# A change to a kernel

A Trainium2 kernel in raw Bass. Each change is traced through the code before it is run; then its result is given, and at the end why.

## The inputs

From the reference program:

~~~python
kernel_name = 'mk_conv_preact_d2_conv_nchw256_r4_c5e8cd'
~~~

The reference program's inputs, by name, type and shape:

~~~text
x: float32 [32, 64, 28, 28]
L0_conv_w1: float32 [256, 64, 3, 3]
L0_conv_bn1_scale: float32 [256]
L0_conv_bn1_bias: float32 [256]
L0_conv_bn1_mean: float32 [256]
L0_conv_bn1_var: float32 [256]
L0_conv_w2: float32 [256, 64, 3, 3]
L0_conv_bn2_scale: float32 [256]
L0_conv_bn2_bias: float32 [256]
L0_conv_bn2_mean: float32 [256]
L0_conv_bn2_var: float32 [256]
L0_conv_lambdas: float32 [4]
L1_conv_masks: float32 [8, 128, 128]
L1_conv_conv_w: float32 [1, 3, 7, 7]
L1_conv_in_gamma: float32 [64]
L1_conv_in_beta: float32 [64]
~~~

## The kernel

This version passes the check below. Parts that the changes do not touch are left out, as marked.

~~~python
from contextlib import ExitStack
import numpy as np
import concourse.bass as bass
from concourse import mybir
ALU = mybir.AluOpType
ACT = mybir.ActivationFunctionType
AX_X = mybir.AxisListType.X
F32 = mybir.dt.float32
BF16 = mybir.dt.bfloat16
F16 = mybir.dt.float16
P = 128
B, C, H, W = 32, 64, 28, 28
HW = H * W
HALF = HW // 2
RH = H // 2
NT = B // 2
G = 4
PW = W + 2
PAD = (H + 2) * PW
PADX = PAD + 32
KS = 5
CH = 4
CP = CH * W
NJ = H // CH
MB, MH, MW = 8, 128, 128
KW = 7
NCH = 3
EPS = 1e-5
ROUND = 1.5 * 2.0 ** 23
SHIFT = 2.0 ** 11
SELECTED = 5.0
K_ID = 0
K_MEAN = K_ID + P
K_PAIR = K_MEAN + 2
K_FOLD = K_PAIR + P
K_SEL = K_FOLD + P
K_RH = K_SEL + 64
K_RW = K_RH + H
K_SCALE = K_RW + CH * CP
K_N = K_SCALE + 1
Q_SCALE, Q_BIAS, Q_MEAN, Q_VAR, Q_LAM, Q_GAMMA, Q_BETA, Q_N = 0, 4, 8, 12, 16, 18, 19, 20
LAST_SKEW = 9
STEPS = NT + LAST_SKEW + 1
class Pair:
    def __init__(self, h, off):
        self.known = isinstance(h, int)
        self.t = h * 2 + off if off else h * 2
        self.half = h + off // 2 if off // 2 else h
        self.par = off % 2
    def runs(self):
        return not self.known or 0 <= self.t < NT
def wait(eng, sem, count):
    if isinstance(count, int) and count <= 0:
        return
    eng.wait_ge(sem, count)
UNITS = ["c1_0", "c1_1", "y", "c1_2", "c1_3", "c2_0", "c2_1"]
SKEW = {"c1": 2, "y": 4, "c2": 3}
def unit_slot(par, name):
    return (len(UNITS) * par + UNITS.index(name)) % 3
def unit_before(step_known, k, par, name):
# ... lines 61 to 71 left out
        if step_known and not 0 <= k - back - SKEW[other.split("_")[0]] < NT:
            continue
        return back, other
def run_steps(eng, first_loop, step):
    for k in range(first_loop):
        step(k // 2, k % 2)
    with eng.Fori(first_loop // 2, NT // 2) as h:
        step(h, 0)
        step(h, 1)
    for k in range(NT, STEPS):
        step(k // 2, k % 2)
def build(nc, x, w1, w2, par, masks, att_w, cst, sel, out):
    x_v = x.rearrange("(t i) c h w -> t (i c) (h w)", i=2)
    out_v = out.rearrange("(t i) c h w -> t (i c) (h w)", i=2)
    m_dram = nc.dram_tensor("mask_rows", (B, HW), F32, kind="Internal").ap()
    a_dram = nc.dram_tensor("attention_rows", (B, HW), F32, kind="Internal").ap()
# ... lines 88 to 90 left out
    with ctx:
        def sb(name, shape, dt):
            return ctx.enter_context(nc.sbuf_tensor(name, shape, dt))
        def sem(name):
            return ctx.enter_context(nc.semaphore(name))
        X = sb("X", [P, NT, HW], F32)
        U = sb("U", [P, 2, PADX], BF16)
        R = sb("R", [P, 2, 2, 2, PAD], BF16)
        relu = sb("relu", [P, 2, HW], BF16)
        S2 = sb("S2", [P, 2, 2, 2, PAD], BF16)
        RD = sb("RD", [P, 2, 2, 2, HW], F16)
        acc0 = sb("acc0", [P, 2, HW], F32)
# ... lines 103 to 135 left out
        cs = sb("cs", [P, K_N], F32)
# ... lines 137 to 143 left out
        shf = sb("shf", [P, 4], F32)
# ... lines 145 to 152 left out
        mfull = sb("mfull", [MH, MB, MW], F32)
        mh = sb("mh", [MW, MB, H], F32)
        mhw = sb("mhw", [CP, MB + 2, NJ], F32)
        mlo = sb("mlo", [CP, MB, NJ], F32)
        mT = sb("mT", [CP, B, NJ], F32)
        mR = sb("mR", [CP, 2, CP], F32)
        w1f = o[:, :, :].rearrange("p a n -> p (a n)")[:, 0:KS * 2 * P]
        w2f = fin[:, :, :].rearrange("p a n -> p (a n)")[:, 0:2 * 9 * 64]
        big = [ctx.enter_context(nc.psum_tensor(f"big{i}", [P, 2, 512], F32)) for i in range(3)]
        small = [ctx.enter_context(nc.psum_tensor(f"small{i}", [P, 512], F32)) for i in range(2)]
# ... lines 163 to 165 left out
        w1_signs, w2_signs, w2_ready = sem("w1_signs"), sem("w2_signs"), sem("w2_ready")
        cleared, prep, prep_pow, bn1_ready = sem("cleared"), sem("prep"), sem("prep_pow"), sem("bn1_ready")
        mix_ready, beta_ready, beta_sum = sem("mix_ready"), sem("beta_ready"), sem("beta_sum")
        mask_h, mask_hs, mask_hw, mask_mix, mask_turned, mask_rows = (
            sem(n) for n in ("mask_h", "mask_hs", "mask_hw", "mask_mix", "mask_turned", "mask_rows"))
# ... lines 171 to 177 left out
        var1, var2, var3 = sem("var1"), sem("var2"), sem("var3")
# ... lines 179 to 183 left out
        conv1_done, relu_done, gated = sem("conv1_done"), sem("relu_done"), sem("gated")
# ... lines 185 to 187 left out
        u_ready, diag_ready, turned, maxed, pooled = (
            sem(n) for n in ("u_ready", "diag_ready", "turned", "maxed", "pooled"))
# ... lines 190 to 206 left out
        def _(sp):
            def load_x(a):
                if not a.runs():
                    return
                waits_apart(sp, a, (x_in[a.par], a.half * 16))
                sp.dma_start(X[:, a.t, :], x_v[a.t]).then_inc(x_in[a.par], 16)
# ... lines 213 to 230 left out
            def load_mask_rows(a):
                if a.par == 0 or not a.runs():
                    return
                waits_apart(sp, a, (att_masked, a.half))
                sp.dma_start(mask_r[:, :], m_group[a.half])\
                  .then_inc(mask_r_in, 16)
            def store_attention(a):
                if a.par == 0 or not a.runs():
                    return
                waits_apart(sp, a, (att_masked, a.half + 1))
                sp.dma_start(a_group[a.half], att_m[:, :]).then_inc(att_stored, 16)
            def load_attention(a):
                if not a.runs():
                    return
                waits_apart(sp, a, (att_stored, (a.half + 1) * 16), (o_ready, a.t - 1))
                for i in range(2):
                    sp.dma_start(att_b[64 * i:64 * i + 64, a.par, :],
                                 a_dram[a.t * 2 + i].partition_broadcast(64)).then_inc(att_bc[a.par], 16)
            def store_out(a):
                if not a.runs():
                    return
                waits_apart(sp, a, (fin_added, a.t + 1))
                sp.dma_start(out_v[a.t], fin[:, a.par, :]).then_inc(stored[a.par], 16)
            def step(h, j):
                if not (isinstance(h, int) and h == 0):
                    load_x(Pair(h, j))
                if Pair(h, j - 8).par == 0:
                    load_attention(Pair(h, j - 8))
                    load_attention(Pair(h, j - 7))
                load_mask(Pair(h, j - 3))
                load_mask_rows(Pair(h, j - 6))
                store_out(Pair(h, j - 10))
                spread_signs(Pair(h, j - 1))
                store_attention(Pair(h, j - 6))
            sp.dma_start(w1f, w1).then_inc(w1_in, 16)
            load_x(Pair(0, 0))
            sp.dma_start(cs[:, :], cst).then_inc(cst_in, 16)
            load_x(Pair(0, 1))
            sp.dma_start(w2f, w2).then_inc(w2_in, 16)
            for k in range(3):
                step(k // 2, k % 2)
            for g in range(2):
                sp.wait_ge(mask_rows, g + 1)
                sp.dma_start(m_dram.rearrange("(g b) (j n) -> g (b j) n", g=2, n=CP)[g], mR[:, g, :])\
                  .then_inc(mask_stored, 16)
            sp.wait_ge(mask_stored, 32)
            for k in range(3, 12):
                step(k // 2, k % 2)
            with sp.Fori(12 // 2, NT // 2) as h:
                step(h, 0)
                step(h, 1)
            for k in range(NT, STEPS + 1):
                step(k // 2, k % 2)
            for i in range(2):
                sp.wait_ge(stored[i], NT // 2 * 16)
        @block.gpsimd
        def _(pool):
            pool.memset(mhalf[:, :], -0.5).then_inc(half_ready, 1)
            pool.memset(U[:, :, :], 0.0).then_inc(cleared, 1)
            pool.memset(S2[:, :, :, :, :], 0.0).then_inc(cleared, 1)
            pool.memset(red[:, :, :, :], 0.0).then_inc(cleared, 1)
            pool.wait_ge(half_ready, 1)
# ... lines 293 to 296 left out
            def power1(a):
                if a.runs():
                    pool.wait_ge(var1, a.t + 1)
                    wait(pool, acc0_ready, a.t - 1)
                    pool.tensor_tensor(r1[:, a.par:a.par + 1], ve1[:, a.par:a.par + 1], mhalf[:, 0:1],
                                       ALU.pow).then_inc(rstd1, 1)
# ... lines 303 to 314 left out
            def mask_column(a):
                if not a.runs():
                    return
                wait(pool, mask_mix, 8)
                wait(pool, att_done, a.half)
                pool.tensor_copy(red[:, 2, 1:NJ + 1, 2 * a.par:2 * a.par + 2].rearrange("p j b -> p b j"),
                                 mT[:, bass.ds(a.t * 2, 2), :])\
                    .then_inc(mask_col, 1)
            def mask_attention(a):
                if a.par == 0 or not a.runs():
                    return
                pool.wait_ge(sigm, a.half + 1)
                pool.wait_ge(mask_r_in, (a.half + 1) * 16)
                wait(pool, att_stored, a.half * 16)
                pool.tensor_tensor(att_m[:, :], att_s[:, :], mask_r[:, :], ALU.mult).then_inc(att_masked, 1)
            def power3(a):
                if a.runs():
                    pool.wait_ge(var3, a.t + 1)
                    wait(pool, affine3, a.t - 1)
                    pool.tensor_tensor(r3[:, a.par:a.par + 1], ve3[:, a.par:a.par + 1], mhalf[:, 0:1],
                                       ALU.pow).then_inc(rstd3, 1)
            def last_sum(a):
                if a.runs():
                    pool.wait_ge(fin_relu, a.t + 1)
                    pool.tensor_tensor(fin[:, a.par, :], fin[:, a.par, :], X[:, a.t, :], ALU.add)\
                        .then_inc(fin_added, 1)
            def step(h, j):
                mask_attention(Pair(h, j - 6))
                power1(Pair(h, j - 1))
                last_sum(Pair(h, j - 10))
                mask_column(Pair(h, j - 5))
                power3(Pair(h, j - 9))
                power2(Pair(h, j - 4))
            for k in range(12):
                step(k // 2, k % 2)
            with pool.Fori(12 // 2, NT // 2) as h:
                step(h, 0)
                step(h, 1)
            for k in range(NT, STEPS + 1):
                step(k // 2, k % 2)
        @block.scalar
        def _(act):
            act.dma_start(prm[:, :], par).then_inc(par_in, 16)
            act.dma_start(mfull[:, :, :], masks.rearrange("b h w -> h b w")).then_inc(mask_in, 16)
            act.dma_start(selz[:, :, :], sel).then_inc(att_in, 16)
            act.dma_start(atw[:, :], att_w).then_inc(att_in, 16)
            act.wait_ge(w1_in, 16)
            act.activation(w1s[:, :, :].rearrange("p k o -> p (k o)"), w1f, ACT.Sign).then_inc(w1_signs, 1)
            def sign_x(a):
                if not a.runs():
                    return
                wait(act, cleared, 1)
                act.wait_ge(mean1, a.t + 1)
                wait(act, spread[a.par], a.half * 64)
                act.activation(U[:, a.par, PW + 1:PW + 1 + H * PW].rearrange("p (h w) -> p h w", w=PW)[:, :, 0:W],
                               X[:, a.t, :].rearrange("p (h w) -> p h w", w=W), ACT.Sign,
                               bias=nm1[:, a.par:a.par + 1]).then_inc(signed, 1)
            def relu_unit(a, n):
                if not a.runs():
                    return
                act.wait_ge(conv1_done, a.t * 4 + n + 1)
                wait(act, gated, a.t * 4 + (n - 1) if n != 1 else a.t * 4)
                q = n % 2
                act.activation(relu[:, n % 2, :].rearrange("p (a n) -> p a n", a=2),
                               big[unit_slot((a.par + SKEW["c1"]) % 2, f"c1_{n}")][:, :, 0:HALF], ACT.Relu,
                               bias=shf[:, q:q + 1], scale=inv[:, q:q + 1]).then_inc(relu_done, 1)
            def start_sum(a):
                if not a.runs():
                    return
                act.wait_ge(bias1, a.t + 1)
                wait(act, y_added, a.t - 1)
                act.activation(acc0[:, a.par, :], X[:, a.t, :], ACT.Identity, bias=b1[:, a.par:a.par + 1],
                               scale=r1[:, a.par:a.par + 1]).then_inc(acc0_ready, 1)
            def sigmoid(a):
                if a.par == 0 or not a.runs():
                    return
                act.wait_ge(att_done, a.half + 1)
                wait(act, att_masked, a.half)
                act.activation(att_s[:, :], small[1][0:4 * NJ, 0:CP], ACT.Sigmoid).then_inc(sigm, 1)
            def last_relu(a):
                if not a.runs():
                    return
                act.wait_ge(affine3, a.t + 1)
                wait(act, stored[a.par], a.half * 16)
                act.activation(fin[:, a.par, :], o[:, a.par, :], ACT.Relu, bias=bi3[:, a.par:a.par + 1],
                               scale=sc3[:, a.par:a.par + 1]).then_inc(fin_relu, 1)
            def step(h, j):
                sigmoid(Pair(h, j - 6))
                relu_unit(Pair(h, j - 2), 0)
                sign_x(Pair(h, j - 1))
                relu_unit(Pair(h, j - 2), 1)
                start_sum(Pair(h, j - 3))
                relu_unit(Pair(h, j - 2), 2)
                relu_unit(Pair(h, j - 2), 3)
                last_relu(Pair(h, j - 9))
            for k in range(2):
                step(0, k)
            act.wait_ge(w2_in, 16)
            act.activation(w2s[:, :, :, :].rearrange("p q t o -> p (q t o)"), w2f, ACT.Sign).then_inc(w2_signs, 1)
            act.wait_ge(bn1_ready, 1)
            for k in range(2, 12):
                step(k // 2, k % 2)
            with act.Fori(12 // 2, NT // 2) as h:
                step(h, 0)
                step(h, 1)
            for k in range(NT, STEPS):
                step(k // 2, k % 2)
        @block.vector
        def _(dve):
# ... lines 424 to 428 left out
            def stats_x(a):
                if not a.runs():
                    return
                waits_apart(dve, a, (x_in[a.par], (a.half + 1) * 16), (local1, a.t), (group1, a.t - 1),
                            (var1, a.t - 1))
                stats_of(a, 0, X[:, a.t, :], stats1, local1, mv1)
# ... lines 435 to 443 left out
            def terms1(a):
                if not a.runs():
                    return
                wait(dve, signed, a.t - 1)
                wait(dve, rstd1, a.t - 1)
                wait(dve, bias1, a.t - 1)
                wait(dve, var1, a.t)
                group_terms(a, mv1, nm1[:, a.par:a.par + 1], small[1], group1, mean1, steps1, ve1, var1)
            def make_bias1(a):
                if not a.runs():
                    return
                dve.wait_ge(rstd1, a.t + 1)
                if a.known and a.t == 0:
                    dve.wait_ge(beta_ready, 1)
                wait(dve, acc0_ready, a.t - 1)
                dve.scalar_tensor_tensor(b1[:, a.par:a.par + 1], nm1[:, a.par:a.par + 1],
                                         r1[:, a.par:a.par + 1], beta[:, :], ALU.mult, ALU.add)\
                   .then_inc(bias1, 1)
            def gate(a, n):
                if not a.runs():
                    return
                dve.wait_ge(relu_done, a.t * 4 + n + 1)
                wait(dve, conv2_done, a.t * 2 - 2)
                i, q = n // 2, n % 2
                dst = S2[:, a.par, i, q, PW + 1:PW + 1 + (H - 1) * PW + W]
                dst = bass.AP(dst.tensor, dst.offset, [list(dst.ap[0]), [PW, H], [1, W]])
                dve.tensor_scalar(dst, relu[:, n % 2, :].rearrange("p (h w) -> p h w", w=W), 0.0, None,
                                  ALU.is_gt).then_inc(gated, 1)
            def split_sums(a, i):
                if not a.runs():
                    return
                dve.wait_ge(conv2_done, a.t * 2 + i + 1)
                wait(dve, y_done, a.t - 1)
                v = big[unit_slot((a.par + SKEW["c2"]) % 2, f"c2_{i}")][:, :, 0:HALF]
                whole = RD[:, a.par, i, 0, :].rearrange("p (a n) -> p a n", a=2)
                dve.tensor_scalar(whole, v, ROUND, ROUND, ALU.add, ALU.subtract).then_inc(rounded, 1)
                dve.wait_ge(rounded, a.t * 2 + i + 1)
                dve.tensor_tensor(RD[:, a.par, i, 1, :].rearrange("p (a n) -> p a n", a=2), whole, v,
                                  ALU.subtract).then_inc(split, 1)
# ... lines 483 to 497 left out
            def terms2(a):
                if not a.runs():
                    return
                wait(dve, var2, a.t)
                wait(dve, rstd2, a.t - 1)
                group_terms(a, mv2, nm2[:, bass.ds(a.t, 1)], small[0], group2, mean2, steps2, ve2, var2)
            def make_u(a):
                if not a.runs():
                    return
                dve.wait_ge(mask_bc[a.par], (a.half + 1) * 32)
                wait(dve, turned, a.t * 3 - 3)
                dve.scalar_tensor_tensor(u[:, a.par, :], X[:, a.t, :], nm2[:, bass.ds(a.t, 1)],
                                         mask_b[:, a.par, :], ALU.add, ALU.mult).then_inc(u_ready, 1)
            def reduce_chunks(a, n):
                if not a.runs():
                    return
                dve.wait_ge(turned, a.t * 3 + n + 1)
                wait(dve, att_done, a.half)
                j0, nj = 3 * n, min(3, NJ - 3 * n)
                ps = small[n % 2][0:CP, 0:nj * (P + 2)].rearrange("p (j m) -> p j m", m=P + 2)
                dst = [red[:, c, 1 + j0:1 + j0 + nj, 2 * a.par:2 * a.par + 2] for c in range(2)]
                dve.tensor_reduce(dst[1], ps[:, :, 0:P].rearrange("p j (i c) -> p j i c", i=2), AX_X, ALU.max)\
                   .then_inc(maxed, 1)
                dve.tensor_copy(dst[0], ps[:, :, P:P + 2]).then_inc(pooled, 1)
            def attend(a):
                if not a.runs():
                    return
# ... lines 525 to 536 left out
            def affine(a):
                if not a.runs():
                    return
                dve.wait_ge(rstd3, a.t + 1)
                dve.tensor_scalar(sc3[:, a.par:a.par + 1], r3[:, a.par:a.par + 1], r2[:, bass.ds(a.t, 1)],
                                  g5[:, 0:1], ALU.mult, ALU.mult).then_inc(steps3, 1)
                dve.wait_ge(steps3, a.t * 3 + 3)
                dve.scalar_tensor_tensor(bi3[:, a.par:a.par + 1], mv3[:, a.par, 0:1], sc3[:, a.par:a.par + 1],
                                         g5[:, 1:2], ALU.mult, ALU.subtract, reverse1=True)\
                   .then_inc(affine3, 1)
            def step(h, j):
                gate(Pair(h, j - 2), 0)
                split_sums(Pair(h, j - 4), 1)
                terms1(Pair(h, j - 1))
                make_bias1(Pair(h, j - 2))
                gate(Pair(h, j - 2), 1)
                finish_block(Pair(h, j - 4))
                reduce_chunks(Pair(h, j - 5), 0)
                gate(Pair(h, j - 2), 2)
                reduce_chunks(Pair(h, j - 5), 1)
                gate(Pair(h, j - 2), 3)
                reduce_chunks(Pair(h, j - 5), 2)
                stats_x(Pair(h, j))
                attend(Pair(h, j - 9))
                split_sums(Pair(h, j - 3), 0)
                terms2(Pair(h, j - 4))
                affine(Pair(h, j - 9))
                make_u(Pair(h, j - 4))
            n_prep = [0]
            def link(ins):
                n_prep[0] += 1
                ins.then_inc(prep, 1)
                dve.wait_ge(prep, n_prep[0])
            def scales():
# ... lines 571 to 574 left out
                link(dve.tensor_tensor(tmp[:, :], prm[:, Q_MEAN:Q_MEAN + 4], inv[:, :], ALU.mult))
                dve.tensor_tensor(shf[:, :], prm[:, Q_BIAS:Q_BIAS + 4], tmp[:, :], ALU.subtract)\
                   .then_inc(bn1_ready, 1)
                dve.wait_ge(bn1_ready, 1)
                link(dve.tensor_tensor(kap[:, :], shf[:, 2:4], prm[:, Q_LAM:Q_LAM + 2], ALU.mult))
                dve.tensor_tensor(kaps[:, :], kap[:, 0:1], kap[:, 1:2], ALU.add).then_inc(beta_sum, 1)
                link(dve.tensor_tensor(alpha[:, 0:1], inv[:, 3:4], prm[:, Q_LAM + 1:Q_LAM + 2], ALU.mult))
# ... lines 582 to 589 left out
            def mix_weights():
# ... lines 591 to 595 left out
                dve.wait_ge(beta_sum, 2)
                dve.tensor_copy(beta[:, :], small[0][:, 0:1]).then_inc(beta_ready, 1)
            def scale_w2():
                dve.wait_ge(w2_signs, 1)
                dve.tensor_scalar(w2t[:, :, :, :].rearrange("p q t o -> p (q t o)"),
                                  w2s[:, :, :, :].rearrange("p q t o -> p (q t o)"),
                                  cs[:, K_SCALE:K_SCALE + 1], None, ALU.mult).then_inc(w2_ready, 1)
            def mask_work():
                dve.wait_ge(mask_h, 1)
                dve.tensor_copy(mh[:, :, :].rearrange("p b h -> p (b h)"), big[2][:, 0, 0:MB * H])\
                   .then_inc(mask_hs, 1)
                dve.wait_ge(mask_hw, 1)
                ps = big[2][0:CP, 1, 0:MB * NJ].rearrange("p (b j) -> p b j", j=NJ)
                dve.tensor_copy(mhw[:, 1:MB + 1, :], ps).then_inc(mask_hs, 1)
                dve.tensor_copy(mhw[:, 0, :], ps[:, 0, :]).then_inc(mask_hs, 1)
                dve.tensor_copy(mhw[:, MB + 1, :], ps[:, MB - 1, :]).then_inc(mask_hs, 1)
                dve.wait_ge(mask_hs, 4)
                n_r = B // MB
                m_v = mT[:, :, :].rearrange("p (b r) j -> p b r j", r=n_r)
# ... lines 615 to 621 left out
                    dve.scalar_tensor_tensor(m_v[:, :, r, :], mhw[:, lo + 1:lo + 1 + MB, :], hi_w, mlo[:, :, :],
                                             ALU.mult, ALU.add).then_inc(mask_mix, 1)
                    dve.wait_ge(mask_mix, 2 * r + 2)
                for g in range(2):
                    dve.wait_ge(mask_turned, g + 1)
                    dve.tensor_copy(mR[:, g, :], big[2][0:CP, g, 0:CP]).then_inc(mask_rows, 1)
            def band_work():
                dve.wait_ge(band_made, 1)
                n = NCH * 3 * CH
                for i in range(2):
                    dve.tensor_copy(band[:, :, RH * i:RH * (i + 1)],
                                    big[1][0:CP, i, 0:RH * n].rearrange("p (w c) -> p c w", c=n))\
                       .then_inc(band_ready, 1)
            step(0, 0)
            scales()
            step(0, 1)
            dve.wait_ge(cleared, 3)
            mix_weights()
            scale_w2()
            mask_work()
            band_work()
            for k in range(2, 12):
                step(k // 2, k % 2)
            with dve.Fori(12 // 2, NT // 2) as h:
                step(h, 0)
                step(h, 1)
            for k in range(NT, STEPS):
                step(k // 2, k % 2)
        @block.tensor
        def _(pe):
            def group_stats(a, mv, local, ps, group):
                pe.wait_ge(local, a.t + 1)
                pe.matmul(ps[:, 0:2], cs[:, K_PAIR:K_PAIR + P], mv[:, a.par, :], start=True, stop=True)\
                  .then_inc(group, 1)
            def after_sigmoid(h, off):
                b = Pair(h, off if off % 2 else off - 1)
                if b.runs():
                    pe.wait_ge(sigm, b.half + 1)
            def stats_x(a):
                if not a.runs():
                    return
                b = Pair(a.h, a.off - 5)
                if b.runs():
                    pe.wait_ge(pooled, b.t * 3 + 2)
                after_sigmoid(a.h, a.off - 5)
                wait(pe, var1, a.t)
                group_stats(a, mv1, local1, small[1], group1)
            def stats_x1(a):
                if not a.runs():
                    return
                b = Pair(a.h, a.off - 1)
                if b.runs():
                    pe.wait_ge(pooled, b.t * 3 + 3)
                group_stats(a, mv2, local2, small[0], group2)
            def free_big(name, h, j):
                known = isinstance(h, int)
# ... lines 678 to 692 left out
            def conv1(h, j, n):
# ... lines 694 to 701 left out
                for hh in range(2):
                    for s, (copy, dy, dx) in enumerate(taps):
                        mm = pe.matmul(acc[:, hh, 0:HALF], w1s[:, s, q * P:(q + 1) * P],
                                       window(RH * hh, dy, dx, R[:, a.par, i, copy, :]),
                                       start=(s == 0), stop=(s == KS - 1))
                mm.then_inc(conv1_done, 1)
            def conv2(h, j, i):
                a = Pair(h, j - SKEW["c2"])
                if not a.runs():
                    return
                free_big(f"c2_{i}", h, j)
                pe.wait_ge(gated, a.t * 4 + 2 * i + 2)
                acc = big[unit_slot(j, f"c2_{i}")]
                for hh in range(2):
                    for t in range(9):
                        for q in range(2):
                            mm = pe.matmul(acc[64 * q:64 * q + 64, hh, 0:HALF], w2t[:, q, t, :],
                                           window(RH * hh, t // 3, t % 3, S2[:, a.par, i, q, :]),
                                           start=(t == 0), stop=(t == 8))
                mm.then_inc(conv2_done, 1)
            def mix(h, j):
                a = Pair(h, j - SKEW["y"])
# ... lines 724 to 728 left out
                for hh in range(2):
                    for m in range(6):
                        for i in range(2):
                            mm = pe.matmul(acc[64 * i:64 * i + 64, hh, 0:HALF], wa[:, m // 3, m % 3, :],
                                           RD[:, a.par, i, m // 3, HALF * hh:HALF * (hh + 1)],
                                           start=(m == 0), stop=(m == 5))
                mm.then_inc(y_done, 1)
            def turn(a, n):
                if not a.runs():
                    return
                if n == 0:
                    pe.wait_ge(u_ready, a.t + 1)
                    pe.wait_ge(diag_ready, a.t + 1)
                elif n == 1:
                    after_sigmoid(a.h, a.off - 1)
                    b = Pair(a.h, a.off + 4)
                    if b.runs():
                        pe.wait_ge(var1, b.t + 1)
                else:
                    pe.wait_ge(pooled, a.t * 3 + 1)
                for j in range(3 * n, min(3 * n + 3, NJ)):
                    at = (j - 3 * n) * (P + 2)
                    mm = pe.matmul(small[n % 2][0:CP, at:at + P + 2], u[:, a.par, CP * j:CP * (j + 1)],
                                   diag[:, a.par, :], start=True, stop=True)
                mm.then_inc(turned, 1)
            def attention(a):
                if a.par == 0 or not a.runs():
                    return
                pe.wait_ge(pooled, a.t * 3 + 3)
                pe.wait_ge(mask_col, a.t + 1)
                b = Pair(a.h, a.off + 4)
                if b.runs():
                    pe.wait_ge(var1, b.t + 1)
                for m in range(9):
                    c, dj = m // 3, m % 3
                    mm = pe.matmul(small[1][0:4 * NJ, 0:CP], red[:, c, dj:dj + NJ, :].rearrange("p j b -> p (j b)"),
                                   band[:, m * CH:(m + 1) * CH, :].rearrange("p k w -> p (k w)"),
                                   start=(m == 0), stop=(m == 8))
                mm.then_inc(att_done, 1)
            def step(h, j):
                def at(skew):
                    a = Pair(h, j - skew)
                    a.h, a.off = h, j - skew
                    return a
                attention(at(6))
                conv1(h, j, 0)
                stats_x(at(1))
                conv1(h, j, 1)
                mix(h, j)
                turn(at(5), 0)
                conv1(h, j, 2)
                turn(at(5), 1)
                conv1(h, j, 3)
                turn(at(5), 2)
                conv2(h, j, 0)
                stats_x1(at(4))
                conv2(h, j, 1)
            def resize_mask():
                pe.wait_ge(mask_in, 16)
                for b in range(MB):
                    mm = pe.matmul(big[2][:, 0, b * H:(b + 1) * H], mfull[:, b, :], cs[:, K_RH:K_RH + H],
                                   start=True, stop=True)
                mm.then_inc(mask_h, 1)
            def resize_mask_w():
                pe.wait_ge(mask_hs, 1)
                for k in range(CH):
                    mm = pe.matmul(big[2][0:CP, 1, 0:MB * NJ], cs[:, K_RW + CP * k:K_RW + CP * (k + 1)],
                                   mh[:, :, k:H:CH], start=(k == 0), stop=(k == CH - 1))
                mm.then_inc(mask_hw, 1)
            def band_matrices():
                pe.wait_ge(att_in, 32)
                n = NCH * 3 * CH
                for w in range(W):
                    mm = pe.matmul(big[1][0:CP, w // RH, (w % RH) * n:(w % RH + 1) * n],
                                   selz[:, w, :], atw[:, :], start=True, stop=True)
                mm.then_inc(band_made, 1)
            def turn_mask():
                pe.wait_ge(mask_mix, 8)
                for g in range(2):
                    pe.matmul(big[2][0:CP, g, 0:CP], mT[:, 16 * g:16 * g + 16, :].rearrange("p b j -> p (b j)"),
                              cs[0:CP, K_ID:K_ID + CP], start=True, stop=True).then_inc(mask_turned, 1)
            pe.wait_ge(cst_in, 16)
            step(0, 0)
            step(0, 1)
            resize_mask()
            pe.wait_ge(beta_sum, 1)
            pe.matmul(small[0][:, 0:1], cs[:, K_FOLD:K_FOLD + P], kaps[:, :], start=True, stop=True)\
              .then_inc(beta_sum, 1)
            resize_mask_w()
            band_matrices()
            turn_mask()
            pe.wait_ge(mask_rows, 2)
            pe.wait_ge(band_ready, 2)
            pe.wait_ge(beta_ready, 1)
            pe.wait_ge(w1_signs, 1)
            step(1, 0)
            pe.wait_ge(w2_ready, 1)
            pe.wait_ge(mix_ready, 6)
            for k in range(3, 10):
                step(k // 2, k % 2)
            with pe.Fori(10 // 2, NT // 2) as h:
                step(h, 0)
                step(h, 1)
            for k in range(NT, STEPS):
# ... lines 833 to 837 left out
    at = (np.arange(n_out, dtype=f) + f(0.5)) * inv - f(0.5)
# ... lines 839 to 858 left out
def kernel(x, L0_conv_w1, L0_conv_bn1_scale, L0_conv_bn1_bias, L0_conv_bn1_mean, L0_conv_bn1_var, L0_conv_w2,
# ... lines 860 to 872 left out
    for at, one, two in ((Q_SCALE, L0_conv_bn1_scale, L0_conv_bn2_scale), (Q_BIAS, L0_conv_bn1_bias, L0_conv_bn2_bias),
                         (Q_MEAN, L0_conv_bn1_mean, L0_conv_bn2_mean), (Q_VAR, L0_conv_bn1_var, L0_conv_bn2_var)):
# ... lines 875 to 877 left out
    prm[:, Q_GAMMA] = np.tile(np.asarray(L1_conv_in_gamma), 2)
    prm[:, Q_BETA] = np.tile(np.asarray(L1_conv_in_beta), 2)
# ... lines 880 to 893 left out
    args = {n: nc.dram_tensor(f"in_{n}", a.shape, mybir.dt.from_np(a.dtype), kind="ExternalInput").ap()
            for n, a in arrays.items()}
    out = nc.dram_tensor("out", (B, C, H, W), F32, kind="ExternalOutput").ap()
# ... lines 897 to 900 left out
~~~

## The check

Each version is built for the chip and then run in the instruction-level simulator with its race detector on. The run must end, and the outputs must be finite and agree with the reference within bounds. A version can fail by a data race, a semaphore race, a deadlock, NaN or inf, wrong values, a read of memory that it has not written, or a refusal by the build. The simulator fills memory that was never written with NaN and refuses most reads of bytes that still belong to an earlier tile. The race detector takes semaphore waits and drains, with what follows from them, as order. Queue order serves between TensorE's matmuls and transposes, except in the row-tile case below; on another engine it does not order a compute instruction's write after an earlier compute instruction's read, whatever the distance. It also counts as data races, when nothing orders them, two engines on one PSUM bank and 32-partition quadrant, reads included; two matmuls from different row tiles of one tiling mode into one bank and quadrant; and two Pool instructions in which different Q7 cores both read or both write the same 16 partitions, the cores being counted from each operand's start partition. A wait on an engine's compute instruction covers its earlier compute instructions. Most reads of SBUF or PSUM bytes last written under another tensor's name are refused, padding included.

## Change 1, to the kernel above

~~~diff
--- before.py
+++ after.py
@@ -39,8 +39,9 @@
 K_SCALE = K_RW + CH * CP
 K_N = K_SCALE + 1
 Q_SCALE, Q_BIAS, Q_MEAN, Q_VAR, Q_LAM, Q_GAMMA, Q_BETA, Q_N = 0, 4, 8, 12, 16, 18, 19, 20
-LAST_SKEW = 9
-STEPS = NT + LAST_SKEW + 1
+LAST_SKEW = 7
+STEPS = NT + LAST_SKEW
+FIRST_LOOP = 8
 class Pair:
     def __init__(self, h, off):
         self.known = isinstance(h, int)
@@ -53,8 +54,8 @@
     if isinstance(count, int) and count <= 0:
         return
     eng.wait_ge(sem, count)
-UNITS = ["c1_0", "c1_1", "y", "c1_2", "c1_3", "c2_0", "c2_1"]
-SKEW = {"c1": 2, "y": 4, "c2": 3}
+UNITS = ["c1_0", "c1_1", "c2_0", "y", "c1_2", "c1_3", "c2_1"]
+SKEW = {"c1": 1, "y": 3, "c2": 2}
 def unit_slot(par, name):
     return (len(UNITS) * par + UNITS.index(name)) % 3
 def unit_before(step_known, k, par, name):
@@ -72,14 +73,6 @@
         if step_known and not 0 <= k - back - SKEW[other.split("_")[0]] < NT:
             continue
         return back, other
-def run_steps(eng, first_loop, step):
-    for k in range(first_loop):
-        step(k // 2, k % 2)
-    with eng.Fori(first_loop // 2, NT // 2) as h:
-        step(h, 0)
-        step(h, 1)
-    for k in range(NT, STEPS):
-        step(k // 2, k % 2)
 def build(nc, x, w1, w2, par, masks, att_w, cst, sel, out):
     x_v = x.rearrange("(t i) c h w -> t (i c) (h w)", i=2)
     out_v = out.rearrange("(t i) c h w -> t (i c) (h w)", i=2)
@@ -96,7 +89,7 @@
         X = sb("X", [P, NT, HW], F32)
         U = sb("U", [P, 2, PADX], BF16)
         R = sb("R", [P, 2, 2, 2, PAD], BF16)
-        relu = sb("relu", [P, 2, HW], BF16)
+        relu = sb("relu", [P, G, HW], BF16)
         S2 = sb("S2", [P, 2, 2, 2, PAD], BF16)
         RD = sb("RD", [P, 2, 2, 2, HW], F16)
         acc0 = sb("acc0", [P, 2, HW], F32)
@@ -252,16 +245,15 @@
                 waits_apart(sp, a, (fin_added, a.t + 1))
                 sp.dma_start(out_v[a.t], fin[:, a.par, :]).then_inc(stored[a.par], 16)
             def step(h, j):
-                if not (isinstance(h, int) and h == 0):
-                    load_x(Pair(h, j))
-                if Pair(h, j - 8).par == 0:
-                    load_attention(Pair(h, j - 8))
-                    load_attention(Pair(h, j - 7))
+                load_x(Pair(h, j + 2))
+                load_mask_rows(Pair(h, j - 4))
                 load_mask(Pair(h, j - 3))
-                load_mask_rows(Pair(h, j - 6))
-                store_out(Pair(h, j - 10))
-                spread_signs(Pair(h, j - 1))
-                store_attention(Pair(h, j - 6))
+                store_attention(Pair(h, j - 5))
+                if Pair(h, j - 5).par == 1:
+                    load_attention(Pair(h, j - 6))
+                    load_attention(Pair(h, j - 5))
+                spread_signs(Pair(h, j))
+                store_out(Pair(h, j - 7))
             sp.dma_start(w1f, w1).then_inc(w1_in, 16)
             load_x(Pair(0, 0))
             sp.dma_start(cs[:, :], cst).then_inc(cst_in, 16)
@@ -274,12 +266,12 @@
                 sp.dma_start(m_dram.rearrange("(g b) (j n) -> g (b j) n", g=2, n=CP)[g], mR[:, g, :])\
                   .then_inc(mask_stored, 16)
             sp.wait_ge(mask_stored, 32)
-            for k in range(3, 12):
-                step(k // 2, k % 2)
-            with sp.Fori(12 // 2, NT // 2) as h:
+            for k in range(3, FIRST_LOOP):
+                step(k // 2, k % 2)
+            with sp.Fori(FIRST_LOOP // 2, (NT - 2) // 2) as h:
                 step(h, 0)
                 step(h, 1)
-            for k in range(NT, STEPS + 1):
+            for k in range(NT - 2, STEPS):
                 step(k // 2, k % 2)
             for i in range(2):
                 sp.wait_ge(stored[i], NT // 2 * 16)
@@ -339,18 +331,18 @@
                     pool.tensor_tensor(fin[:, a.par, :], fin[:, a.par, :], X[:, a.t, :], ALU.add)\
                         .then_inc(fin_added, 1)
             def step(h, j):
-                mask_attention(Pair(h, j - 6))
-                power1(Pair(h, j - 1))
-                last_sum(Pair(h, j - 10))
-                mask_column(Pair(h, j - 5))
-                power3(Pair(h, j - 9))
-                power2(Pair(h, j - 4))
-            for k in range(12):
-                step(k // 2, k % 2)
-            with pool.Fori(12 // 2, NT // 2) as h:
+                mask_attention(Pair(h, j - 5))
+                mask_column(Pair(h, j - 4))
+                power3(Pair(h, j - 7))
+                power1(Pair(h, j))
+                last_sum(Pair(h, j - 7))
+                power2(Pair(h, j - 3))
+            for k in range(FIRST_LOOP):
+                step(k // 2, k % 2)
+            with pool.Fori(FIRST_LOOP // 2, NT // 2) as h:
                 step(h, 0)
                 step(h, 1)
-            for k in range(NT, STEPS + 1):
+            for k in range(NT, STEPS):
                 step(k // 2, k % 2)
         @block.scalar
         def _(act):
@@ -373,9 +365,9 @@
                 if not a.runs():
                     return
                 act.wait_ge(conv1_done, a.t * 4 + n + 1)
-                wait(act, gated, a.t * 4 + (n - 1) if n != 1 else a.t * 4)
+                wait(act, gated, a.t * 4 + n - 3 if n != 3 else a.t * 4)
                 q = n % 2
-                act.activation(relu[:, n % 2, :].rearrange("p (a n) -> p a n", a=2),
+                act.activation(relu[:, n, :].rearrange("p (a n) -> p a n", a=2),
                                big[unit_slot((a.par + SKEW["c1"]) % 2, f"c1_{n}")][:, :, 0:HALF], ACT.Relu,
                                bias=shf[:, q:q + 1], scale=inv[:, q:q + 1]).then_inc(relu_done, 1)
             def start_sum(a):
@@ -399,22 +391,22 @@
                 act.activation(fin[:, a.par, :], o[:, a.par, :], ACT.Relu, bias=bi3[:, a.par:a.par + 1],
                                scale=sc3[:, a.par:a.par + 1]).then_inc(fin_relu, 1)
             def step(h, j):
-                sigmoid(Pair(h, j - 6))
-                relu_unit(Pair(h, j - 2), 0)
-                sign_x(Pair(h, j - 1))
-                relu_unit(Pair(h, j - 2), 1)
-                start_sum(Pair(h, j - 3))
-                relu_unit(Pair(h, j - 2), 2)
-                relu_unit(Pair(h, j - 2), 3)
-                last_relu(Pair(h, j - 9))
+                sigmoid(Pair(h, j - 5))
+                relu_unit(Pair(h, j - 1), 0)
+                relu_unit(Pair(h, j - 1), 1)
+                start_sum(Pair(h, j - 2))
+                sign_x(Pair(h, j))
+                last_relu(Pair(h, j - 7))
+                relu_unit(Pair(h, j - 1), 2)
+                relu_unit(Pair(h, j - 1), 3)
             for k in range(2):
                 step(0, k)
             act.wait_ge(w2_in, 16)
             act.activation(w2s[:, :, :, :].rearrange("p q t o -> p (q t o)"), w2f, ACT.Sign).then_inc(w2_signs, 1)
             act.wait_ge(bn1_ready, 1)
-            for k in range(2, 12):
-                step(k // 2, k % 2)
-            with act.Fori(12 // 2, NT // 2) as h:
+            for k in range(2, FIRST_LOOP):
+                step(k // 2, k % 2)
+            with act.Fori(FIRST_LOOP // 2, NT // 2) as h:
                 step(h, 0)
                 step(h, 1)
             for k in range(NT, STEPS):
@@ -467,7 +459,7 @@
                 i, q = n // 2, n % 2
                 dst = S2[:, a.par, i, q, PW + 1:PW + 1 + (H - 1) * PW + W]
                 dst = bass.AP(dst.tensor, dst.offset, [list(dst.ap[0]), [PW, H], [1, W]])
-                dve.tensor_scalar(dst, relu[:, n % 2, :].rearrange("p (h w) -> p h w", w=W), 0.0, None,
+                dve.tensor_scalar(dst, relu[:, n, :].rearrange("p (h w) -> p h w", w=W), 0.0, None,
                                   ALU.is_gt).then_inc(gated, 1)
             def split_sums(a, i):
                 if not a.runs():
@@ -514,7 +506,7 @@
                 dve.wait_ge(turned, a.t * 3 + n + 1)
                 wait(dve, att_done, a.half)
                 j0, nj = 3 * n, min(3, NJ - 3 * n)
-                ps = small[n % 2][0:CP, 0:nj * (P + 2)].rearrange("p (j m) -> p j m", m=P + 2)
+                ps = small[n // 2][0:CP, 0:nj * (P + 2)].rearrange("p (j m) -> p j m", m=P + 2)
                 dst = [red[:, c, 1 + j0:1 + j0 + nj, 2 * a.par:2 * a.par + 2] for c in range(2)]
                 dve.tensor_reduce(dst[1], ps[:, :, 0:P].rearrange("p j (i c) -> p j i c", i=2), AX_X, ALU.max)\
                    .then_inc(maxed, 1)
@@ -545,23 +537,23 @@
                                          g5[:, 1:2], ALU.mult, ALU.subtract, reverse1=True)\
                    .then_inc(affine3, 1)
             def step(h, j):
-                gate(Pair(h, j - 2), 0)
-                split_sums(Pair(h, j - 4), 1)
-                terms1(Pair(h, j - 1))
-                make_bias1(Pair(h, j - 2))
-                gate(Pair(h, j - 2), 1)
-                finish_block(Pair(h, j - 4))
-                reduce_chunks(Pair(h, j - 5), 0)
-                gate(Pair(h, j - 2), 2)
-                reduce_chunks(Pair(h, j - 5), 1)
-                gate(Pair(h, j - 2), 3)
-                reduce_chunks(Pair(h, j - 5), 2)
+                split_sums(Pair(h, j - 3), 1)
                 stats_x(Pair(h, j))
-                attend(Pair(h, j - 9))
-                split_sums(Pair(h, j - 3), 0)
-                terms2(Pair(h, j - 4))
-                affine(Pair(h, j - 9))
-                make_u(Pair(h, j - 4))
+                gate(Pair(h, j - 1), 0)
+                attend(Pair(h, j - 7))
+                gate(Pair(h, j - 1), 1)
+                reduce_chunks(Pair(h, j - 4), 0)
+                make_bias1(Pair(h, j - 1))
+                split_sums(Pair(h, j - 2), 0)
+                terms1(Pair(h, j))
+                affine(Pair(h, j - 7))
+                finish_block(Pair(h, j - 3))
+                reduce_chunks(Pair(h, j - 4), 1)
+                gate(Pair(h, j - 1), 2)
+                gate(Pair(h, j - 1), 3)
+                reduce_chunks(Pair(h, j - 4), 2)
+                terms2(Pair(h, j - 3))
+                make_u(Pair(h, j - 3))
             n_prep = [0]
             def link(ins):
                 n_prep[0] += 1
@@ -640,9 +632,9 @@
             scale_w2()
             mask_work()
             band_work()
-            for k in range(2, 12):
-                step(k // 2, k % 2)
-            with dve.Fori(12 // 2, NT // 2) as h:
+            for k in range(2, FIRST_LOOP):
+                step(k // 2, k % 2)
+            with dve.Fori(FIRST_LOOP // 2, NT // 2) as h:
                 step(h, 0)
                 step(h, 1)
             for k in range(NT, STEPS):
@@ -653,8 +645,9 @@
                 pe.wait_ge(local, a.t + 1)
                 pe.matmul(ps[:, 0:2], cs[:, K_PAIR:K_PAIR + P], mv[:, a.par, :], start=True, stop=True)\
                   .then_inc(group, 1)
-            def after_sigmoid(h, off):
-                b = Pair(h, off if off % 2 else off - 1)
+            def after_sigmoid(a):
+                off = a.step - 5
+                b = Pair(a.h, off if off % 2 else off - 1)
                 if b.runs():
                     pe.wait_ge(sigm, b.half + 1)
             def stats_x(a):
@@ -662,8 +655,8 @@
                     return
                 b = Pair(a.h, a.off - 5)
                 if b.runs():
-                    pe.wait_ge(pooled, b.t * 3 + 2)
-                after_sigmoid(a.h, a.off - 5)
+                    pe.wait_ge(pooled, b.t * 3 + 3)
+                after_sigmoid(a)
                 wait(pe, var1, a.t)
                 group_stats(a, mv1, local1, small[1], group1)
             def stats_x1(a):
@@ -671,7 +664,7 @@
                     return
                 b = Pair(a.h, a.off - 1)
                 if b.runs():
-                    pe.wait_ge(pooled, b.t * 3 + 3)
+                    pe.wait_ge(pooled, b.t * 3 + 2)
                 group_stats(a, mv2, local2, small[0], group2)
             def free_big(name, h, j):
                 known = isinstance(h, int)
@@ -705,14 +698,17 @@
                                        window(RH * hh, dy, dx, R[:, a.par, i, copy, :]),
                                        start=(s == 0), stop=(s == KS - 1))
                 mm.then_inc(conv1_done, 1)
-            def conv2(h, j, i):
+            def conv2(h, j, i, between=lambda: None):
                 a = Pair(h, j - SKEW["c2"])
                 if not a.runs():
+                    between()
                     return
                 free_big(f"c2_{i}", h, j)
                 pe.wait_ge(gated, a.t * 4 + 2 * i + 2)
                 acc = big[unit_slot(j, f"c2_{i}")]
                 for hh in range(2):
+                    if hh == 1:
+                        between()
                     for t in range(9):
                         for q in range(2):
                             mm = pe.matmul(acc[64 * q:64 * q + 64, hh, 0:HALF], w2t[:, q, t, :],
@@ -739,16 +735,17 @@
                 if n == 0:
                     pe.wait_ge(u_ready, a.t + 1)
                     pe.wait_ge(diag_ready, a.t + 1)
+                    pe.wait_ge(var2, a.t + 1)
                 elif n == 1:
-                    after_sigmoid(a.h, a.off - 1)
+                    pe.wait_ge(pooled, a.t * 3 + 1)
+                else:
                     b = Pair(a.h, a.off + 4)
                     if b.runs():
                         pe.wait_ge(var1, b.t + 1)
-                else:
-                    pe.wait_ge(pooled, a.t * 3 + 1)
+                    after_sigmoid(a)
                 for j in range(3 * n, min(3 * n + 3, NJ)):
                     at = (j - 3 * n) * (P + 2)
-                    mm = pe.matmul(small[n % 2][0:CP, at:at + P + 2], u[:, a.par, CP * j:CP * (j + 1)],
+                    mm = pe.matmul(small[n // 2][0:CP, at:at + P + 2], u[:, a.par, CP * j:CP * (j + 1)],
                                    diag[:, a.par, :], start=True, stop=True)
                 mm.then_inc(turned, 1)
             def attention(a):
@@ -756,9 +753,6 @@
                     return
                 pe.wait_ge(pooled, a.t * 3 + 3)
                 pe.wait_ge(mask_col, a.t + 1)
-                b = Pair(a.h, a.off + 4)
-                if b.runs():
-                    pe.wait_ge(var1, b.t + 1)
                 for m in range(9):
                     c, dj = m // 3, m % 3
                     mm = pe.matmul(small[1][0:4 * NJ, 0:CP], red[:, c, dj:dj + NJ, :].rearrange("p j b -> p (j b)"),
@@ -768,21 +762,20 @@
             def step(h, j):
                 def at(skew):
                     a = Pair(h, j - skew)
-                    a.h, a.off = h, j - skew
+                    a.h, a.off, a.step = h, j - skew, j
                     return a
-                attention(at(6))
+                attention(at(5))
                 conv1(h, j, 0)
-                stats_x(at(1))
                 conv1(h, j, 1)
+                turn(at(4), 0)
+                conv2(h, j, 0)
+                stats_x(at(0))
                 mix(h, j)
-                turn(at(5), 0)
+                turn(at(4), 1)
                 conv1(h, j, 2)
-                turn(at(5), 1)
                 conv1(h, j, 3)
-                turn(at(5), 2)
-                conv2(h, j, 0)
-                stats_x1(at(4))
-                conv2(h, j, 1)
+                turn(at(4), 2)
+                conv2(h, j, 1, lambda: stats_x1(at(3)))
             def resize_mask():
                 pe.wait_ge(mask_in, 16)
                 for b in range(MB):
@@ -824,9 +817,9 @@
             step(1, 0)
             pe.wait_ge(w2_ready, 1)
             pe.wait_ge(mix_ready, 6)
-            for k in range(3, 10):
-                step(k // 2, k % 2)
-            with pe.Fori(10 // 2, NT // 2) as h:
+            for k in range(3, FIRST_LOOP):
+                step(k // 2, k % 2)
+            with pe.Fori(FIRST_LOOP // 2, NT // 2) as h:
                 step(h, 0)
                 step(h, 1)
             for k in range(NT, STEPS):
~~~

### Trace

1. Hunks in order.
   - Constants: LAST_SKEW 7, STEPS = 16+7 = 23, FIRST_LOOP = 8.
   - UNITS is reordered and SKEW becomes c1 1, y 3, c2 2; this moves units among the three `big` PSUM tensors.
   - `relu` grows from 2 to 4 slots; `run_steps` is removed.
   - SP: new step order, `load_x` two pairs ahead, `spread_signs` at skew 0, attention loads at j-6 and j-5, new loop bounds.
   - Pool: all skews are smaller.
   - ACT: `relu_unit` at skew 1, `gated` count n-3, `sign_x` at 0, `last_relu` at 7.
   - DVE: `gate` indexes slot n, `reduce_chunks` reads `small[n // 2]`, and the new step has `make_bias1` at skew 1 and `terms1` at skew 0.
   - PE: changed `pooled`/`sigm`/`var1`/`var2` waits, `stats_x1` placed between the halves of conv2, new step order, loop from 8.
   - The straight-line prologues of ACT, DVE and PE (what stands between `step(0, 0)`, `step(0, 1)` and `step(1, 0)`) are not in any hunk.

2. SP loads. Pairs 0 and 1 are loaded ahead; step k loads t = k+2. The traced loop has h = 4..6, and its last trip, j = 1, loads t = 15. The tail starts at k = 14, where t = 16 fails `runs()`. Every pair loads once. The last `store_out` is at k = 22 with t = 15, inside STEPS = 23.

3. `relu` slots. Is slot n free when pair t writes it? The previous reader is gate(t-1, n), which needs gated ≥ 4(t-1)+n+1 = 4t+n-3. The code waits `a.t * 4 + n - 3 if n != 3 else a.t * 4`; for n = 3 both agree. At t = 5, n = 1 the wait is 18, and gate(4, 1) is increment 18. Closed. The growth is 2·784·2 = 3136 bytes per partition. The whole SBUF total cannot be formed from the printed lines.

4. Attention chain, middle trip k = 10. PE runs `attention` for pair 5, with pooled from DVE step 9 and mask_col from Pool step 9. ACT runs the sigmoid of pair 5, then Pool `mask_attention(5)`, whose mask rows SP loaded at step 9 through `load_mask_rows(Pair(h, j - 4))`. SP stores and then loads pairs 4 and 5. The load of 5 waits o_ready ≥ 4, that is attend(3), DVE step 10; attend(3) reads attention loaded at SP step 8. No cycle is seen here.

5. `small` banks. Chunks 0 and 1 use small[0], chunk 2 uses small[1]. `turn` 1 waits pooled 3t+1, so chunk 0 has been read. `turn` 2 waits var1 for the stats of the same step and the sigmoid. `stats_x1` waits pooled 3b+2, covering chunk 1. `turn` 0 waits var2 ≥ t+1, so the previous statistics in small[0] have been read. These guards fit the swap.

6. First trips, DVE. The prologue runs `step(0, 0)`, `scales()`, `step(0, 1)`, `dve.wait_ge(cleared, 3)`, `mix_weights()`. Which functions now run at (0, 1)? With skew 1, `gate(Pair(0, 0), 0)`, `gate(Pair(0, 0), 1)` and `make_bias1(Pair(h, j - 1))` are called with t = 0; Pair(0, 0) is known and runs.
   Inside `make_bias1`: `dve.wait_ge(rstd1, a.t + 1)`, then `if a.known and a.t == 0: dve.wait_ge(beta_ready, 1)`.

7. Who increments beta_ready? The printed increment is `dve.tensor_copy(beta[:, :], small[0][:, 0:1]).then_inc(beta_ready, 1)`, the end of `mix_weights`. That is on the same DVE stream, after the whole of `step(0, 1)`. Formerly `make_bias1` had skew 2 and met t = 0 at k = 2, after `mix_weights`. Now DVE waits for an instruction of its own that stands later in its program. Could another engine supply the count? PE only waits on beta_ready; its beta_sum matmul increments beta_sum. The left-out part of `mix_weights` is on DVE too, behind the same wait. The wait cannot be met on any schedule.

8. Is DVE sure to reach that wait, or does it stop sooner? Gate 0 needs relu_done 1: ACT step(0, 1) runs `relu_unit(Pair(0, 0), 0)` on conv1_done 1, and PE runs conv1 of pair 0 in step(0, 1) once the signs are spread. rstd1 comes from Pool `power1(0)` at k = 0. Either way DVE cannot pass it. Behind it ACT waits at step 2 for conv1(1), and PE's prologue waits for mask_rows and beta_ready, both from later DVE work. The program never ends.

9. Do other prologue faults occur before the stop? ACT's `relu_unit` at k = 1 reads `shf` and `inv`, but `act.wait_ge(bn1_ready, 1)` stands after `for k in range(2)`. The printed path conv1_done ← signed ← mean1 comes from DVE step(0, 0), before `scales()`, so it does not order the shf write. Likewise gate 0 writes S2 in step(0, 1), before `cleared` ≥ 3, while `sign_x` awaits only `cleared` ≥ 1, the U memset. The first looks like an unordered access executed just before the stall; the second is only a doubt. The deciding waits of conv1, `spread_signs` and `group_terms` are partly left out, so these two rest on less than step 7 does.

10. PE's w1s read in step(0, 1) precedes `pe.wait_ge(w1_signs, 1)`. ACT's sign of w1 stands before `sign_x`, so a wait on the spread signs would carry it; that line of conv1 is left out. The reordered `big` units depend on `free_big`, also left out; nothing is concluded there.

11. Weighing. The self-wait on beta_ready at DVE `step(0, 1)` is closed by printed lines and holds on every schedule. The missing bn1_ready ordering could be reported first as a data race if the detector speaks at the access. The forecast is a deadlock, with a data race as the alternative; a pass is very unlikely.

Verdict before the run: it deadlocks (chance of passing: 2 in 100).

### Result

The version failed with a data race.

~~~text
RaceCondition: Single-core race (core 0)
READ(shf) without proper synchronization with prior op WRITE(shf) which is DVE instruction #11, but this READ is only synchronized with DVE instructions through #4.
Prior Instruction I-1063 : DVE TensorTensor wait:S[prep]>=3 out=[dt.float32@shf_set:[[4, 128], [1, 4]]] in=[dt.float32@prm_set+4:[[20, 128], [1, 4]], dt.float32@tmp_set:[[4, 128], [1, 4]]] op=AluOpType.subtract  update:S[bn1_ready]++1
Current Instruction I-726 : ACT Activation wait:S[conv1_done]>=1 out=[dt.bfloat16@relu_set:[[3136, 128], [1, 784]]] in=[dt.float32@big1_set:[[1024, 128], [512, 2], [1, 392]], dt.float32@shf_set:[[4, 128], [1, 1]], dt.float32@inv_set:[[4, 128], [1, 1]], 0] func=ActivationFunctionType.Relu  update:S[relu_done]++1
~~~

## Why change 1 failed

Another version passed the same check. Against the failing version (the hunks that bear on the fault; 4 others are left out):

~~~diff
--- before.py
+++ after.py
@@ -399,12 +399,11 @@
                 last_relu(Pair(h, j - 7))
                 relu_unit(Pair(h, j - 1), 2)
                 relu_unit(Pair(h, j - 1), 3)
-            for k in range(2):
-                step(0, k)
+            step(0, 0)
             act.wait_ge(w2_in, 16)
             act.activation(w2s[:, :, :, :].rearrange("p q t o -> p (q t o)"), w2f, ACT.Sign).then_inc(w2_signs, 1)
             act.wait_ge(bn1_ready, 1)
-            for k in range(2, FIRST_LOOP):
+            for k in range(1, FIRST_LOOP):
                 step(k // 2, k % 2)
             with act.Fori(FIRST_LOOP // 2, NT // 2) as h:
                 step(h, 0)
@@ -614,25 +614,29 @@
                     dve.scalar_tensor_tensor(m_v[:, :, r, :], mhw[:, lo + 1:lo + 1 + MB, :], hi_w, mlo[:, :, :],
                                              ALU.mult, ALU.add).then_inc(mask_mix, 1)
                     dve.wait_ge(mask_mix, 2 * r + 2)
+            def keep_mask_rows():
                 for g in range(2):
                     dve.wait_ge(mask_turned, g + 1)
-                    dve.tensor_copy(mR[:, g, :], big[2][0:CP, g, 0:CP]).then_inc(mask_rows, 1)
+                    dve.tensor_copy(mR[:, g, :], small[g][0:CP, 0:CP]).then_inc(mask_rows, 1)
             def band_work():
                 dve.wait_ge(band_made, 1)
                 n = NCH * 3 * CH
                 for i in range(2):
                     dve.tensor_copy(band[:, :, RH * i:RH * (i + 1)],
-                                    big[1][0:CP, i, 0:RH * n].rearrange("p (w c) -> p c w", c=n))\
+                                    small[i][0:CP, 0:RH * n].rearrange("p (w c) -> p c w", c=n))\
                        .then_inc(band_ready, 1)
+            scales()
             step(0, 0)
-            scales()
-            step(0, 1)
-            dve.wait_ge(cleared, 3)
+            mix_scales()
             mix_weights()
             scale_w2()
             mask_work()
+            dve.wait_ge(cleared, 3)
+            step(0, 1)
+            keep_mask_rows()
+            step(1, 0)
             band_work()
-            for k in range(2, FIRST_LOOP):
+            for k in range(3, FIRST_LOOP):
                 step(k // 2, k % 2)
             with dve.Fori(FIRST_LOOP // 2, NT // 2) as h:
                 step(h, 0)
~~~

The message names ACT's `Relu` activation, waiting on `conv1_done`>=1, reading `shf` unordered with the DVE subtract that increments `bn1_ready`. Change 1 moved `relu_unit` to skew 1, so pair 0 runs at k = 1. ACT's `for k in range(2): step(0, k)` still stands before `act.wait_ge(bn1_ready, 1)`. DVE writes `shf` in `scales()`, after `step(0, 0)`. The semaphores ACT follows reach back only to that step: "through #4", against write #11. The passing kernel had skew 2, so its first `relu_unit` came at k = 2, behind the `bn1_ready` wait.

The deciding rule, a cross-engine read needing a semaphore path from its write, is the checker's as the message states it. The Trainium skill's Big Picture page agrees: engines run in parallel, and unsynchronised access to one memory is a real hazard.

In the first hunk shown, ACT runs only `step(0, 0)` before that wait, which by itself orders the read. The second hunk shown puts `scales()` before `step(0, 0)`, so `sign_x`'s `mean1` wait likely covers the write too. This is a cure, not a silencing.

A chip has no such order either. Stale `shf` depends on timing (not run), but DVE's own wait on `beta_ready` would hang it (not run).

The trace in hindsight. Step 9 found the race; step 11 ranked it wrongly: "closed by printed lines and holds on every schedule" put the deadlock first. Being certain does not make it earlier. Printed order settles it: in DVE's step, `gate(Pair(h, j - 1), 0)` with `dve.wait_ge(relu_done, a.t * 4 + n + 1)` precedes `make_bias1`. DVE therefore cannot reach the `beta_ready` wait until the offending activation has run. Step 8 had even noted that gate 0 needs `relu_done` 1.

Step 8 also misplaces PE's stop. `resize_mask_w` waits `mask_hs` 1, from `mask_work`, so PE stalls there before its `mask_rows` and `beta_ready` waits. It misplaces ACT's stop too: in ACT's `step(0, 1)`, `sign_x` of pair 1 waits `mean1` 2, which comes from `terms1` of pair 1, and DVE's step has that after the blocked `make_bias1`. ACT therefore never reaches step 2.

The deadlock (not run) is absent from the passing version: `mix_weights()` precedes `step(0, 1)`. So is the S2 doubt of step 9: `dve.wait_ge(cleared, 3)` now stands before `step(0, 1)`.

To carry over. When a pipeline skew shrinks, check which straight-line prologue waits the first trip now precedes. With a race and a deadlock both found, follow the blocked engine's earlier waits to see whether the racing instruction must run first.
